# A change to a kernel

A Trainium2 kernel in Tile for eight cores. Each change is traced through the code before it is run; then its result is given, and at the end why.

## The inputs

From the reference program:

~~~python
kernel_name = 'mk_conv_attn_hybrid_d2_conv_nchw512_r2_44bffa'
~~~

The reference program's inputs, by name, type and shape, before any split over the cores:

~~~text
x: bfloat16 [4, 256, 32, 32]
L0_conv_wq: bfloat16 [32, 256]
L0_conv_wk: bfloat16 [32, 256]
L0_conv_wv: bfloat16 [256, 256]
L0_conv_gamma: bfloat16 [1]
L1_attn_gn_scale: bfloat16 [256]
L1_attn_gn_bias: bfloat16 [256]
L1_attn_w_qkv: bfloat16 [256, 768]
L1_attn_b_qkv: bfloat16 [768]
L1_attn_w_proj: bfloat16 [256, 256]
L1_attn_b_proj: bfloat16 [256]
L1_ffn_Wr: bfloat16 [256, 8]
L1_ffn_br: bfloat16 [8]
L1_ffn_W1: bfloat16 [8, 256, 1024]
L1_ffn_b1: bfloat16 [8, 1024]
L1_ffn_W2: bfloat16 [8, 1024, 256]
L1_ffn_b2: bfloat16 [8, 256]
~~~

## The kernel

This version passes the check below. Parts that the changes do not touch are left out, as marked.

~~~python
import numpy as np
from contextlib import ExitStack
from concourse import mybir, bass
from concourse.libnrt import PhysicalAddress, get_dma_mask_from_physical, logical_to_physical_core_id
from concourse.kernels.custom_comms.operand import DstId, remote_transfer
F32 = mybir.dt.float32
BF = mybir.dt.bfloat16
I32 = mybir.dt.int32
I16 = mybir.dt.int16
A = mybir.ActivationFunctionType
ALU = mybir.AluOpType
AX = mybir.AxisListType
PSUM = bass.MemoryType.PSUM
ET = mybir.EngineType
NG = 2
TG = 256
CAP = 64
NS = 8 * CAP
DEN_LO, DEN_HI = 1e-20, 1e34
def input_shard_spec():
    return {"x": (("core_a", "core_b"), None, None, None)}
def bc(ap, axis, n):
    u = ap.unsqueeze(axis)
    shp = list(u.shape)
    shp[axis] = n
    return u.to_broadcast(shp)
def phys_of(arm, logical):
    return logical_to_physical_core_id(logical, arm.node_id_4, trn_type="TRN2")
def send(arm, dst_phys, remote_sem, src, dst, one=False):
    pa = PhysicalAddress.from_phys(dst_phys)
    mask = get_dma_mask_from_physical(arm.pa.phys, dst_phys)
    return remote_transfer(
        dst_ids=[DstId(rid=pa.rid, pnc=pa.pnc)],
        dma_engine_mask=mask & -mask if one else mask,
        remote_sem=remote_sem.sem, src=src, dst=dst)
def n_engines(src_phys, dst_phys):
    return bin(get_dma_mask_from_physical(src_phys, dst_phys)).count("1")
def kernel(tc, ins, outs):
    nc = tc.nc
    ins = {k: v[tuple(slice(None) for _ in v.shape)] for k, v in ins.items()}
    pid = nc.sync.partition_id()
    half = pid % 2
    GROUP = [list(range(8))]
    with ExitStack() as es:
        cp = es.enter_context(tc.tile_pool(name="const", bufs=1))
        wk = es.enter_context(tc.tile_pool(name="work", bufs=2))
        pp = es.enter_context(tc.tile_pool(name="pbuf", bufs=4))
        l0cm = tc.tile_pool(name="l0", bufs=1)
        lp = l0cm.__enter__()
        psS = es.enter_context(tc.tile_pool(name="psS", bufs=2, space=PSUM))
        psA = es.enter_context(tc.tile_pool(name="psA", bufs=2, space=PSUM))
        psG = es.enter_context(tc.tile_pool(name="psG", bufs=2, space=PSUM))
        es.enter_context(tc.manual_schedule(engines={ET.PE, ET.Activation, ET.DVE, ET.SP}))
        def S():
            return psS.tile([128, 2, 512], F32, name="S", tag="S")
        def ACC(shape=(128, 512), dt=F32):
            return psA.tile(list(shape), dt, name="acc", tag="acc")
        def GEN(shape, dt=F32):
            return psG.tile(shape, dt, name="gen", tag="gen")
        cols = [0.0]
        def mm(out, lhsT, rhs, **kw):
            n = 1
            for d in rhs.shape[1:]:
                n *= d
            cols[0] += n * rhs.shape[0] / 128
            nc.tensor.matmul(out, lhsT, rhs, **kw)
        nc.scalar.preload_act_table_set("natural_log_exp_and_others")
        wqk_sb = cp.tile([64, 256], BF, name="wqk_sb")
        nc.scalar.dma_start(out=wqk_sb[0:32], in_=ins["L0_conv_wq"])
        nc.scalar.dma_start(out=wqk_sb[32:64], in_=ins["L0_conv_wk"])
        x_sb = lp.tile([128, 2, 1024], BF, name="x_sb")
# ... lines 72 to 74 left out
        wv_sb = cp.tile([128, 2, 256], BF, name="wv_sb")
        nc.sync.dma_start(out=wv_sb[:], in_=ins["L0_conv_wv"].rearrange("(t p) c -> p t c", p=128))
        gam = cp.tile([128, 1], BF, name="gam")
        nc.scalar.dma_start(out=gam[:], in_=ins["L0_conv_gamma"].unsqueeze(0).to_broadcast([128, 1]))
        wqkv_sb = lp.tile([128, 2, 768], BF, name="wqkv_sb")
        nc.sync.dma_start(out=wqkv_sb[:], in_=ins["L1_attn_w_qkv"].rearrange("(t p) c -> p t c", p=128))
        gns = cp.tile([128, 2], BF, name="gns")
        gnb = cp.tile([128, 2], BF, name="gnb")
        nc.sync.dma_start(out=gns[:], in_=ins["L1_attn_gn_scale"].rearrange("(t p) -> p t", p=128))
        nc.sync.dma_start(out=gnb[:], in_=ins["L1_attn_gn_bias"].rearrange("(t p) -> p t", p=128))
        bqc = cp.tile([128, 2, 4], BF, name="bqc")
# ... lines 86 to 89 left out
        wp_sb = cp.tile([128, 2, 256], BF, name="wp_sb")
        nc.sync.dma_start(out=wp_sb[:], in_=ins["L1_attn_w_proj"].rearrange("(t p) c -> p t c", p=128))
        bp_sb = cp.tile([128, 256], BF, name="bp_sb")
        nc.sync.dma_start(out=bp_sb[:], in_=ins["L1_attn_b_proj"].unsqueeze(0).to_broadcast([128, 256]))
        br_sb = cp.tile([128, 8], BF, name="br_sb")
        nc.sync.dma_start(out=br_sb[:], in_=ins["L1_ffn_br"].unsqueeze(0).to_broadcast([128, 8]))
        wr_sb = cp.tile([128, 2, 8], BF, name="wr_sb")
        nc.sync.dma_start(out=wr_sb[:], in_=ins["L1_ffn_Wr"].rearrange("(t p) c -> p t c", p=128))
        b1_sb = cp.tile([8, 1024], BF, name="b1_sb")
        nc.sync.dma_start(out=b1_sb[:], in_=ins["L1_ffn_b1"])
        b2bc = cp.tile([128, 4, 256], BF, name="b2bc")
        for r in range(2):
            nc.sync.dma_start(out=b2bc[64 * r:64 * r + 64], in_=ins["L1_ffn_b2"].rearrange("(p r) c -> r p c", r=2)[r].unsqueeze(0).to_broadcast([64, 4, 256]))
        W1 = [cp.tile([128, 2, 1024], BF, name=f"w1_{e}") for e in range(8)]
        W2 = [cp.tile([128, 8, 256], BF, name=f"w2_{e}") for e in range(8)]
        def load_w1(e):
            nc.sync.dma_start(out=W1[e][:], in_=ins["L1_ffn_W1"][e].rearrange("(t p) h -> p t h", p=128))
        def load_w2(e):
            nc.sync.dma_start(out=W2[e][:], in_=ins["L1_ffn_W2"][e].rearrange("(t p) c -> p t c", p=128))
        NEARLY = 5
        for e in range(NEARLY):
            load_w1(e)
        jmp = cp.tile([128, 128], F32, name="jmp")
        nc.gpsimd.iota(jmp[:], pattern=[[1, 128]], base=0, channel_multiplier=-1, allow_small_or_imprecise_dtypes=True)
        warm = cp.tile([128, 512], BF, name="warm")
        nc.vector.memset(warm[:], 0.0)
        onesb = cp.tile([128, 128], BF, name="onesb")
        nc.vector.memset(onesb[:], 1.0)
        eps5 = cp.tile([128, 1], F32, name="eps5")
        nc.vector.memset(eps5[:], 1e-5)
        identb = cp.tile([128, 128], BF, name="identb")
        nc.vector.tensor_scalar(identb[:], jmp[:], 0.0, None, op0=ALU.is_equal)
        identf = cp.tile([128, 128], F32, name="identf")
        nc.vector.tensor_scalar(identf[:], jmp[:], 0.0, None, op0=ALU.is_equal)
        v0 = lp.tile([128, 8, 257], BF, name="v0")
        nc.gpsimd.memset(v0[:, :, 256:257], 1.0)
        mhalf = cp.tile([128, 2], F32, name="mhalf")
        nc.gpsimd.memset(mhalf[:], -0.5)
        mone = cp.tile([128, 1], F32, name="mone")
        nc.gpsimd.memset(mone[:], -1.0)
        jg = cp.tile([128, 16, 8], I32, name="jg")
        nc.gpsimd.iota(jg[:], pattern=[[8, 16], [0, 8]], base=0, channel_multiplier=-1)
        jgf = cp.tile([128, 128], F32, name="jgf")
        nc.gpsimd.tensor_copy(jgf[:], jg[:].rearrange("p a b -> p (a b)"))
        U = cp.tile([128, 128], BF, name="U")
        nc.gpsimd.tensor_scalar(U[:], jmp[:], 0.0, None, op0=ALU.is_gt)
        v1 = cp.tile([128, 8, 8, 33], BF, name="v1")
        nc.gpsimd.memset(v1[:, :, :, 32:33], 1.0)
        g1 = cp.tile([128, 128], F32, name="g1")
        nc.gpsimd.tensor_scalar(g1[:], jgf[:], 0.0, 1.0 / 8192, op0=ALU.is_le, op1=ALU.mult)
        g2 = cp.tile([128, 128], F32, name="g2")
        nc.gpsimd.tensor_scalar(g2[:], jgf[:], -8.0, None, op0=ALU.is_gt)
        Gm = cp.tile([128, 128], F32, name="Gm")
        nc.gpsimd.tensor_tensor(Gm[:], g1[:], g2[:], op=ALU.mult)
        hm2 = cp.tile([128, 2], F32, name="hm2")
# ... lines 145 to 147 left out
        gnsf = cp.tile([128, 2], F32, name="gnsf")
        nc.gpsimd.tensor_copy(gnsf[:], gns[:])
        wru = lp.tile([128, 2, 3, 256], BF, name="wru")
        for k in range(2):
            nc.gpsimd.tensor_copy(wru[:, k].rearrange("p t (h d) -> p t h d", h=8), wqkv_sb[:, k].rearrange("p (h t d) -> p t h d", h=8, t=3))
        brb = cp.tile([128, 8], F32, name="brb")
        nc.gpsimd.tensor_copy(brb[:], br_sb[:])
        iot = cp.tile([128, NS], I16, name="iot")
        nc.gpsimd.iota(iot[:], pattern=[[1, NS]], base=1, channel_multiplier=0)
        eid = cp.tile([128, 8], F32, name="eid")
        nc.gpsimd.iota(eid[:], pattern=[[1, 8]], base=0, channel_multiplier=0, allow_small_or_imprecise_dtypes=True)
        off2 = cp.tile([128, 2, 8], F32, name="off2")
        nc.gpsimd.iota(off2[:], pattern=[[0, 2], [CAP, 8]], base=1, channel_multiplier=0, allow_small_or_imprecise_dtypes=True)
        pw = S()
        def dummy(n, i=0, w=512):
            for _ in range(n):
                mm(pw[:, i, 0:w], warm[:, 0:128], warm[:, 0:w], start=True, stop=True, skip_group_check=True)
# ... lines 165 to 168 left out
        wqT = cp.tile([128, 2, 4, 32], BF, name="wqT")
        wkT = cp.tile([128, 2, 4, 32], BF, name="wkT")
# ... lines 171 to 173 left out
        qT0 = lp.tile([128, 1024], BF, name="qT0")
        kT0 = lp.tile([128, 512], BF, name="kT0")
# ... lines 176 to 188 left out
        wvT = cp.tile([128, 2, 256], BF, name="wvT")
# ... lines 190 to 193 left out
        gamf = cp.tile([128, 1], F32, name="gamf")
        nc.vector.tensor_copy(gamf[:], gam[:])
        nc.vector.tensor_copy(qT0[:, 512:1024], gq1[:])
        def l0_scores(ip):
            s = S()
            for r in range(2):
                ib = 2 * ip + r
                rg = 32 * (ib % 4)
                mm(s[:, r], qT0[rg:rg + 32, ib * 128:(ib + 1) * 128], kT0[rg:rg + 32, :], start=True, stop=True)
            return s
        def l0_v(ip):
            g = GEN([128, 2, 256])
            for r in range(2):
                ib = 2 * ip + r
                for k in range(2):
                    mm(g[:, r], x_sb[:, k, ib * 128:(ib + 1) * 128], wvT[:, k], start=(k == 0), stop=(k == 1))
            nc.vector.tensor_scalar(v0[:, 2 * ip:2 * ip + 2, 0:256], g[:], gamf[:], None, op0=ALU.mult)
        P0 = [pp.tile([128, 2, 512], BF, name="P", tag="P") for _ in range(4)]
        os_ = [ACC(), ACC()]
        def l0_exp(ip, s):
            nc.scalar.activation(P0[ip][:], s[:], A.Exp)
        def l0_pv(jb, ip):
            for r in range(2):
                ib = 2 * ip + r
                mm(os_[jb][:, 0:257], P0[ip][:, r, jb * 128:(jb + 1) * 128], v0[:, ib], start=(ib == 0), stop=(ib == 7))
# ... lines 219 to 236 left out
        xT = lp.tile([128, 4, 256], BF, name="xT")
# ... lines 238 to 245 left out
        for jb in (2, 3):
            for ip in range(4):
                l0_pv(jb, ip)
        t0 = lp.tile([128, 4, 256], F32, name="t0")
        t1b = lp.tile([128, 4, 256], BF, name="t1b")
        sqt = lp.tile([128, 4, 256], BF, name="sqt")
        base = cp.tile([128, 4, 256], F32, name="base")
        junk = lp.tile([128, 256], BF, name="junk")
        sm, ss, den, deni, mean, msq, var, rl, rs, nm2, r1 = ([lp.tile([128, 2], F32, name=f"{n}{i}") for i in range(2)] for n in (
            "sm", "ss", "den", "deni", "mean", "msq", "var", "rl", "rs", "nm2", "r1"))
        def den_of(jb):
            i, c = jb // 2, slice(jb % 2, jb % 2 + 1)
            nc.vector.tensor_scalar(den[i][:, c], os_[jb][:, 256:257], 1e-30, None, op0=ALU.max)
        def rec_of(jb):
            i, c = jb // 2, slice(jb % 2, jb % 2 + 1)
            nc.vector.reciprocal(deni[i][:, c], den[i][:, c])
        def t0_of(jb):
            i, c = jb // 2, slice(jb % 2, jb % 2 + 1)
            nc.vector.scalar_tensor_tensor(t0[:, jb], os_[jb][:, 0:256], deni[i][:, c], xT[:, jb], op0=ALU.mult, op1=ALU.add, accum_out=sm[i][:, c])
        def sq_of(jb):
            i, c = jb // 2, slice(jb % 2, jb % 2 + 1)
            nc.scalar.activation(junk[:], t0[:, jb], A.Square, accum_out=ss[i][:, c])
        def mean_of(i):
            nc.vector.tensor_scalar(mean[i][:], sm[i][:], 1.0 / 256, None, op0=ALU.mult)
        def msq_of(i):
            nc.vector.tensor_tensor(msq[i][:], mean[i][:], mean[i][:], op=ALU.mult)
        def var_of(i):
            nc.vector.scalar_tensor_tensor(var[i][:], ss[i][:], 1.0 / 256, msq[i][:], op0=ALU.mult, op1=ALU.subtract)
        def rs_of(i):
            nc.scalar.activation(rl[i][:], var[i][:], A.Ln, bias=eps5[:])
            nc.scalar.activation(rs[i][:], rl[i][:], A.Exp, scale=-0.5)
        def t1_of(jb):
            i, c = jb // 2, slice(jb % 2, jb % 2 + 1)
            nc.vector.tensor_scalar(t1b[:, jb], t0[:, jb], mean[i][:, c], rs[i][:, c], op0=ALU.subtract, op1=ALU.mult)
        def sqt_of(jb):
            nc.vector.tensor_tensor(sqt[:, jb], t1b[:, jb], t1b[:, jb], op=ALU.mult)
# ... lines 282 to 307 left out
        bad0 = lp.tile([128, 4], BF, name="bad0")
        for i in range(2):
            hi = lp.tile([128, 2], F32, name=f"bhi{i}")
            lo = lp.tile([128, 2], F32, name=f"blo{i}")
# ... lines 312 to 317 left out
        flag0 = lp.tile([1, 1], I32, name="flag0")
# ... lines 319 to 333 left out
        hTo = cp.tile([128, 1024], BF, name="hTo")
        hTp = cp.tile([128, 1024], BF, name="hTp")
        sto = cp.tile([128, 4], F32, name="sto")
        stp = cp.tile([128, 4], F32, name="stp")
        pst = ACC()
        gT_ = [GEN([128, 512], BF), GEN([128, 512], BF)]
        def stat_mm(i, src, jb, first):
            for k in range(2):
                c = 2 * k + i
                mm(pst[:, c:c + 1], src[:, jb, k * 128:(k + 1) * 128], onesb[:, 0:1], start=(first and k == 0), stop=(jb == 3), skip_group_check=True)
        for jb in range(4):
# ... lines 345 to 349 left out
        for jb in range(4):
# ... lines 351 to 354 left out
        def slow_l0():
            with tc.tile_pool(name="slow0", bufs=1) as sp:
                sT = sp.tile([128, 1024], F32, name="sT")
                pe = sp.tile([128, 1024], BF, name="pe")
                pn = sp.tile([128, 1024], BF, name="pn")
                pT = sp.tile([128, 8, 128], BF, name="pT")
                av = sp.tile([128, 256], F32, name="av")
                mx = sp.tile([128, 512], F32, name="mx")
                df = sp.tile([128, 512], F32, name="df")
                nmx = sp.tile([128, 1], F32, name="nmx")
                ds = sp.tile([128, 1], F32, name="ds")
                rds = sp.tile([128, 1], F32, name="rds")
# ... lines 367 to 429 left out
        gate = cp.tile([128, 4], F32, name="gate")
        nc.sync.dma_start(out=gate[:], in_=stp[:])
        dummy(4)
        bqk = cp.tile([128, 6], F32, name="bqk")
        nc.vector.tensor_tensor(bqk[:].rearrange("p (g t) -> p g t", t=3), pb.rearrange("p (g t) -> p g t", t=3), bqc[:, :, 0:3], op=ALU.add)
        bqm = cp.tile([128, 1], F32, name="bqm")
        nc.vector.tensor_tensor(bqm[:], bqk[:, 0:1], hm2[:, 1:2], op=ALU.mult)
        wr3 = cp.tile([128, 2, 3, 256], BF, name="wr3")
# ... lines 438 to 446 left out
        gmu = cp.tile([128, 2, 2], F32, name="gmu")
        nc.vector.tensor_copy(gmu[:], ggv)
        gb_ = cp.tile([128, 2], F32, name="gb_")
        nc.vector.scalar_tensor_tensor(gb_[:], gmu[:, :, 0], -1.0, gmu[:, :, 0], op0=ALU.mult, op1=ALU.mult)
        gvar = cp.tile([128, 2], F32, name="gvar")
        nc.vector.tensor_tensor(gvar[:], gb_[:], gmu[:, :, 1], op=ALU.add)
        gl_ = cp.tile([128, 2], F32, name="gl_")
        nc.scalar.activation(gl_[:], gvar[:], A.Ln, bias=eps5[:])
        grs = cp.tile([128, 2], F32, name="grs")
        nc.scalar.activation(grs[:], gl_[:], A.Exp, scale=-0.5)
        dummy(5)
        hn = [cp.tile([128, 2, 512], BF, name=f"hn{i}") for i in range(2)]
        def norm_h(i, lo, n):
            for k in range(2):
                nc.vector.tensor_scalar(hn[i][:, k, lo:lo + n], (hTo, hTp)[i][:, k * 512 + lo:k * 512 + lo + n], gmu[:, k, 0:1], grs[:, k:k + 1], op0=ALU.subtract, op1=ALU.mult)
        norm_h(0, 0, 256)
        norm_h(0, 256, 256)
        base2 = cp.tile([128, 2, 4, 256], BF, name="base2")
        for jb in range(4):
            i, c = jb // 2, slice(jb % 2, jb % 2 + 1)
            nc.gpsimd.tensor_scalar(base[:, jb], t0[:, jb], r1[i][:, c], nm2[i][:, c], op0=ALU.mult, op1=ALU.add)
        qm = [cp.tile([128, 2, 512], BF, name=f"qm{g}") for g in range(2)]
        kT = [cp.tile([128, 1024], BF, name=f"kT{g}") for g in range(2)]
        def q_mm(g, lo, n, tile):
            for k in range(2):
                mm(tile[:, 0:n], wr3[:, k, 0, g * 128:(g + 1) * 128], hn[0][:, k, lo:lo + n], start=(k == 0), stop=(k == 1))
        def k_mm(g, ch, tile):
            for k in range(2):
                mm(tile[:], wr3[:, k, 1, g * 128:(g + 1) * 128], hn[ch][:, k], start=(k == 0), stop=(k == 1))
        def make_k(g, ch):
            gk = GEN([128, 512])
            k_mm(g, ch, gk)
            nc.vector.tensor_scalar(kT[g][:, ch * 512:(ch + 1) * 512], gk[:], bqk[:, 3 * g + 1:3 * g + 2], None, op0=ALU.add)
        def make_v(ip):
            g = GEN([128, 2, 256])
            for r in range(2):
                b = 2 * ip + r
                for k in range(2):
                    mm(g[:, r], hn[b // 4][:, k, (b % 4) * 128:(b % 4 + 1) * 128], wr3[:, k, 2], start=(k == 0), stop=(k == 1))
            nc.vector.tensor_copy(v1[:, 2 * ip:2 * ip + 2, :, 0:32], g[:].rearrange("p a (h d) -> p a h d", h=8))
# ... lines 487 to 503 left out
        SCALE = float(1.0 / np.sqrt(32.0))
        baseT = cp.tile([128, 2, 2, 512], BF, name="baseT")
        baseT32 = cp.tile([128, 2, 512], F32, name="baseT32")
        lb = cp.tile([128, 4, 8], F32, name="lb")
        b1T = cp.tile([128, 8, 8], BF, name="b1T")
        prow = cp.tile([128, 256], F32, name="prow")
        cm = cp.tile([128, 8], F32, name="cm")
        wrf = cp.tile([128, 2, 8], F32, name="wrf")
        wrc = cp.tile([128, 2, 8], F32, name="wrc")
        wr2 = cp.tile([128, 2, 2, 8], BF, name="wr2")
        wpT = cp.tile([128, 2, 256], BF, name="wpT")
        wpr = cp.tile([128, 2, 2, 8], BF, name="wpr")
        vbc = cp.tile([128, 2], BF, name="vbc")
        nc.gpsimd.tensor_copy(vbc[:], bqk[:].rearrange("p (g t) -> p g t", t=3)[:, :, 2])
        nc.gpsimd.tensor_copy(wrf[:], wr_sb[:])
        def prep():
            make_v(0)
            make_k(0, 1)
            yield
            make_v(1)
            yield
            gq = GEN([128, 512])
            q_mm(1, 0, 512, gq)
            qt = wk.tile([128, 512], BF, name="qt")
            nc.vector.tensor_scalar(qt[:], gq[:], bqk[:, 3:4], None, op0=ALU.add)
            for a in range(2):
                nc.gpsimd.tensor_scalar(qm[1][:, a], qt[:], hm2[:, a:a + 1], None, op0=ALU.mult)
            pbc = GEN([128, 256])
            for k in range(2):
                mm(pbc[:], vbc[:, k:k + 1].to_broadcast([128, 128]), wp_sb[:, k], start=(k == 0), stop=(k == 1))
            nc.vector.tensor_tensor(prow[:], pbc[:], bp_sb[:], op=ALU.add)
            for jb in range(4):
                nc.gpsimd.tensor_tensor(base[:, jb], base[:, jb], prow[:], op=ALU.add)
                nc.gpsimd.tensor_copy(base2[:, 0, jb], base[:, jb])
                nc.gpsimd.tensor_tensor(base2[:, 1, jb], base[:, jb], base2[:, 0, jb], op=ALU.subtract)
            yield
            make_v(2)
            pm = GEN([128, 8])
            for k in range(2):
                mm(pm[:], onesb[:], wr_sb[:, k], start=(k == 0), stop=(k == 1), skip_group_check=True)
            nc.vector.tensor_scalar(cm[:], pm[:], 1.0 / 256, None, op0=ALU.mult)
            nc.vector.tensor_tensor(wrc[:], wrf[:], bc(cm[:], 1, 2), op=ALU.subtract)
            nc.vector.tensor_copy(wr2[:, 0], wrc[:])
            nc.vector.tensor_tensor(wr2[:, 1], wrc[:], wr2[:, 0], op=ALU.subtract)
            yield
            make_k(1, 0)
            yield
            make_v(3)
            gw = GEN([128, 2, 256], BF)
            for k in range(2):
                for c in range(2):
                    nc.tensor.transpose(gw[:, c, k * 128:(k + 1) * 128], wp_sb[:, k, c * 128:(c + 1) * 128], identb[:])
            nc.vector.tensor_copy(wpT[:], gw[:])
            yield
            make_k(1, 1)
            yield
            pwr = GEN([128, 2, 8])
            for k in range(2):
# ... lines 562 to 566 left out
            gq = GEN([128, 512])
            q_mm(0, TG, TG, gq)
            for a in range(2):
                nc.vector.tensor_scalar(qm[0][:, a, TG:2 * TG], gq[:, 0:TG], bqk[:, 0:1], hm2[:, a:a + 1], op0=ALU.add, op1=ALU.mult)
            yield
            for i in range(2):
                for c in range(2):
                    gt = GEN([128, 512], BF)
                    for nb in range(4):
                        nc.tensor.transpose(gt[:, nb * 128:(nb + 1) * 128], base2[:, i, nb, c * 128:(c + 1) * 128], identb[:])
                    if i == 0:
                        nc.vector.tensor_scalar(baseT[:, i, c], gt[:], 0.0, None, op0=ALU.add)
                    else:
                        nc.vector.tensor_copy(baseT[:, i, c], gt[:])
                    yield
            nc.gpsimd.tensor_tensor(baseT32[:], baseT[:, 0], baseT[:, 1], op=ALU.add)
            pl = GEN([128, 4, 8])
            for nb in range(4):
                first = True
                for (i, j) in ((0, 0), (0, 1), (1, 0)):
                    for c in range(2):
                        mm(pl[:, nb], baseT[:, i, c, nb * 128:(nb + 1) * 128], wr2[:, j, c], start=first, stop=(i == 1 and c == 1), skip_group_check=True)
                        first = False
                if nb % 2:
                    if nb == 3:
                        nc.vector.tensor_copy(lb[:], pl[:])
                    yield
            gb = GEN([128, 8, 8], BF)
            for hb in range(8):
                nc.tensor.transpose(gb[:, hb], b1_sb[:, hb * 128:(hb + 1) * 128], identb[0:8, 0:8])
            nc.vector.tensor_copy(b1T[:], gb[:])
            yield
        G = [dict(t=t) for t in range(NG)]
        for t in range(NG):
            G[t]["att"] = cp.tile([128, 2, 256], BF, name=f"att{t}")
            G[t]["attT"] = cp.tile([128, 2, 256], BF, name=f"attT{t}")
            G[t]["t2"] = cp.tile([128, 2, 256], F32, name=f"t2_{t}")
            G[t]["t2T"] = cp.tile([128, 2, 256], F32, name=f"t2T_{t}")
            G[t]["DT"] = cp.tile([128, 4, 256], BF, name=f"DT{t}")
            G[t]["D"] = cp.tile([128, 2, NS], BF, name=f"D{t}")
            G[t]["xg"] = cp.tile([128, 2, NS], BF, name=f"xg{t}")
            G[t]["xt"] = cp.tile([128, 2, 256], BF, name=f"xt{t}")
            G[t]["oh"] = cp.tile([128, 2, 8], BF, name=f"oh{t}")
            G[t]["ob"] = cp.tile([128, 2, 256], BF, name=f"ob{t}")
        l0cm.__exit__(None, None, None)
        lp2 = es.enter_context(tc.tile_pool(name="late", bufs=1, reuse_waits="tile"))
        hpool = es.enter_context(tc.tile_pool(name="hpool", bufs=5, reuse_waits="tile"))
        hpre, gT = {}, {}
        every = lp2.tile([128, 7, 2, 2, 256], BF, name="every")
        rcs = cp.tile([128, 4, 2, 4], F32, name="rcs")
        bad = cp.tile([128, 36], BF, name="bad")
        def norm_group(t, g, ov):
            att = G[t]["att"]
            rc = rcs[:, 2 * t + g]
            nc.vector.reciprocal(rc, ov[:, :, :, 32])
            lo = wk.tile([128, 2, 4], F32, name="dlo")
            hi = wk.tile([128, 2, 4], F32, name="dhi")
            nc.gpsimd.tensor_scalar(lo[:], rc, 1.0 / DEN_LO, None, op0=ALU.is_gt)
            nc.gpsimd.tensor_scalar(hi[:], rc, 1.0 / DEN_HI, None, op0=ALU.is_lt)
            nc.gpsimd.tensor_tensor(bad[:, 8 * (2 * t + g):8 * (2 * t + g) + 8].rearrange("p (n h) -> p n h", n=2), lo[:], hi[:], op=ALU.add)
            for nb in range(2):
                nc.vector.tensor_tensor(att[:, nb, g * 128:(g + 1) * 128].rearrange("p (h d) -> p h d", h=4), ov[:, nb, :, 0:32], bc(rc[:, nb], 2, 32), op=ALU.mult)
        def att_T(t, k):
            ga = GEN([128, 256], BF)
            for nb in range(2):
                nc.tensor.transpose(ga[:, nb * 128:(nb + 1) * 128], G[t]["att"][:, nb, k * 128:(k + 1) * 128], identb[:])
            nc.vector.tensor_copy(G[t]["attT"][:, k], ga[:])
        def proj_mm(gp, gl, attT):
            for nb in range(2):
                for k in range(2):
                    mm(gp[:, nb], attT[:, k, nb * 128:(nb + 1) * 128], wp_sb[:, k], start=(k == 0), stop=(k == 1), skip_group_check=True)
            for nb in range(2):
                for k in range(2):
                    for i in range(2):
                        mm(gl[:, nb], attT[:, k, nb * 128:(nb + 1) * 128], wpr[:, i, k], start=(k == 0 and i == 0), stop=(k == 1 and i == 1), skip_group_check=True)
        def projT_mm(gpT, attT):
            for c in range(2):
                for k in range(2):
                    mm(gpT[:, c], wp_sb[:, k, c * 128:(c + 1) * 128], attT[:, k], start=(k == 0), stop=(k == 1), skip_group_check=True)
        def front(t):
            d = G[t]
            attT, t2, t2T, xt, oh = d["attT"], d["t2"], d["t2T"], d["xt"], d["oh"]
            att_T(t, 1)
            yield
            gp = GEN([128, 2, 256])
            gl = GEN([128, 2, 8])
            proj_mm(gp, gl, attT)
            mv = wk.tile([128, 2, 2], F32, name="fmv")
            rs = wk.tile([128, 2], F32, name="frs")
            bs = wk.tile([128, 2, 6], F32, name="fbs")
            for nb in range(2):
                nc.vector.tensor_tensor(t2[:, nb], gp[:, nb], base[:, 2 * t + nb], op=ALU.add)
            for nb in range(2):
                nc.vector.bn_stats(bs[:, nb], t2[:, nb])
            for nb in range(2):
                nc.vector.bn_aggr(mv[:, nb], bs[:, nb])
            la = wk.tile([128, 2, 8], F32, name="la")
            nc.vector.tensor_tensor(la[:], gl[:], lb[:, 2 * t:2 * t + 2], op=ALU.add)
            ve = wk.tile([128, 2], F32, name="ve")
            nc.vector.tensor_scalar(ve[:], mv[:, :, 1], 1e-5, None, op0=ALU.add)
            nc.gpsimd.tensor_tensor(rs[:], ve[:], mhalf[:], op=ALU.pow)
            for nb in range(2):
                nc.gpsimd.tensor_scalar(xt[:, nb], t2[:, nb], mv[:, nb, 0:1], rs[:, nb:nb + 1], op0=ALU.subtract, op1=ALU.mult)
            yield
            gpT = GEN([128, 2, 256])
            projT_mm(gpT, attT)
            nc.vector.tensor_tensor(t2T[:], gpT[:], baseT32[:, :, t * TG:(t + 1) * TG], op=ALU.add)
            yield
            lg = wk.tile([128, 2, 8], F32, name="lg")
            for nb in range(2):
                nc.vector.scalar_tensor_tensor(lg[:, nb], la[:, nb], rs[:, nb:nb + 1], brb[:], op0=ALU.mult, op1=ALU.add)
            m8 = wk.tile([128, 2, 8], F32, name="m8")
            i8 = wk.tile([128, 2, 8], mybir.dt.uint32, name="i8")
            for nb in range(2):
                nc.vector.max(m8[:, nb], lg[:, nb])
            for nb in range(2):
                nc.vector.max_index(i8[:, nb], m8[:, nb], lg[:, nb])
            nc.vector.tensor_tensor(oh[:], bc(eid[:], 1, 2), i8[:, :, 0:1].to_broadcast([128, 2, 8]), op=ALU.is_equal)
            yield
            main_slots(t)
            yield
            for k in range(2):
                gather_k(t, k, nc.vector)
                yield
        def rank_mm(gx, oh):
            mm(gx[:, :, 0], U[:], bc(oh[:, 0], 1, 2), start=True, stop=True, skip_group_check=True)
            mm(gx[:, :, 1], onesb[:], bc(oh[:, 0], 1, 2), start=True, stop=False, skip_group_check=True)
            mm(gx[:, :, 1], U[:], bc(oh[:, 1], 1, 2), start=False, stop=True, skip_group_check=True)
        def main_slots(t):
# ... lines 696 to 698 left out
            ohk = wk.tile([128, 2, 8], F32, name="ohk")
            nc.vector.scalar_tensor_tensor(ohk[:], gx[:, 0], float(CAP), oh[:], op0=ALU.is_lt, op1=ALU.mult)
            gx3 = wk.tile([128, 2, 8], F32, name="gx3")
            slot = wk.tile([128, 2], F32, name="slot")
            gxo = wk.tile([128, 2, 8], F32, name="gxo")
# ... lines 704 to 709 left out
        def gather_k(t, k, eng):
            d = G[t]
            g = GEN([128, NS])
            for nb in range(2):
                mm(g[:], d["xt"][:, nb, k * 128:(k + 1) * 128], d["D"][:, nb], start=(nb == 0), stop=(nb == 1))
            if eng is nc.scalar:
                nc.scalar.copy(d["xg"][:, k], g[:])
            else:
                nc.vector.tensor_copy(d["xg"][:, k], g[:])
        def DT_mm(t, bank):
            gd = bank
            for sb in range(4):
                for nb in range(2):
                    nc.tensor.transpose(gd[:, sb, nb * 128:(nb + 1) * 128], G[t]["D"][:, nb, sb * 128:(sb + 1) * 128], identb[:])
            return gd
        def make_DT(t, eng):
            d = G[t]
            gd = GEN([128, 4, 256], BF)
            for sb in range(4):
                for nb in range(2):
                    nc.tensor.transpose(gd[:, sb, nb * 128:(nb + 1) * 128], d["D"][:, nb, sb * 128:(sb + 1) * 128], identb[:])
            if eng is nc.scalar:
                nc.scalar.copy(d["DT"][:], gd[:])
            else:
                nc.vector.tensor_copy(d["DT"][:], gd[:])
        def w1_mm(t, e, g):
            for hb in range(8):
                for k in range(2):
                    mm(g[:, hb], W1[e][:, k, hb * 128:(hb + 1) * 128], G[t]["xg"][:, k, e * CAP:(e + 1) * CAP], start=(k == 0), stop=(k == 1), skip_group_check=True)
        def w1_one(t, e):
            g = GEN([128, 8, CAP])
            w1_mm(t, e, g)
            if e % 2 == 0:
                hpre[t, e // 2] = hpool.tile([128, 2, 8, CAP], BF, name="hpre", tag="hpre")
            nc.vector.tensor_tensor(hpre[t, e // 2][:, e % 2], g[:], bc(b1T[:, :, e], 2, CAP), op=ALU.add)
        def w1_all(t):
            for e in range(8):
                w1_one(t, e)
                w1_done.append(e)
                yield
        def gelu_pair(t, p):
            gT[t, p] = hpool.tile([128, 2, 8, CAP], BF, name="gT", tag="gT")
            nc.scalar.activation(gT[t, p][:], hpre[t, p][:], A.Gelu)
        def w2_pair(t, p, gy, first):
            for hb in range(8):
                for r in range(2):
                    e = 2 * p + r
                    mm(gy[64 * r:64 * r + 64, :], gT[t, p][:, r, hb], W2[e][:, hb], start=(hb == 0 and first), stop=(hb == 7), skip_group_check=True)
        def y_pair(t, p, Y, gz):
            for c in range(2):
                mm(gz[:, c], Y[:, c * 128:(c + 1) * 128], G[t]["DT"][:, p], start=(p == 0 and c == 0), stop=(p == 3), skip_group_check=True)
        def finish_group(t, gz):
            d = G[t]
            for c in range(2):
                nc.vector.tensor_tensor(d["ob"][:, c], gz[:, c], d["t2T"][:, c], op=ALU.add)
        steps = [(t, g, m) for t in range(NG) for g in range(2) for m in range(8)]
        def scores(i, n=0):
            t, g, m = steps[i]
            s = S()
            w = min(512, int(n - cols[0] - 512))
            if w >= 64:
                mm(s[:, 1, 0:w], warm[:, 0:128], warm[:, 0:w], start=True, stop=True, skip_group_check=True)
            cols[0] = 0.0
            for b in range(2):
                mm(s[:, b].rearrange("p (a n) -> p a n", a=2), kT[g][64 * b:64 * b + 64, m * 128:(m + 1) * 128], qm[g][64 * b:64 * b + 64, :, t * TG:(t + 1) * TG], start=True, stop=True, skip_group_check=True)
            return s
        pend = [scores(0), scores(1)]
        fill = []
        w1_done = []
        def run_fill(n=1):
            for _ in range(n):
                while fill:
                    try:
                        next(fill[0])
                        break
                    except StopIteration:
                        fill.pop(0)
        def spaced(gen, gaps):
            for n in gaps:
                next(gen, None)
                for _ in range(n):
                    yield
            yield from gen
        fill.append(prep())
        def pv(i, P):
            t, g, m = steps[i]
            if m == 0:
                acc = ACC()
                ovs[t, g] = acc[:, 0:264].rearrange("p (n h d) -> p n h d", n=2, h=4)
            for h in range(4):
                for nb in range(2):
                    mm(ovs[t, g][:, nb, h], P[:, h, nb * 128:(nb + 1) * 128], v1[:, m, 4 * g + h], start=(m == 0 and h == 0 and nb == 0), stop=(m == 7 and h == 3 and nb == 1), skip_group_check=True)
        ovs = {}
        prev = None
        for i, (t, g, m) in enumerate(steps):
            P = pp.tile([128, 4, TG], BF, name="P", tag="P")
# ... lines 806 to 813 left out
            if i in (10, 27):
                att_T(t, 0)
            if i != 16:
                run_fill()
            if i + 2 < len(steps):
                pend.append(scores(i + 2, 950))
            prev = P
        pv(len(steps) - 1, prev)
        Ys = [[lp2.tile([128, 256], BF, name=f"Y{t}{p}") for p in range(4)] for t in range(NG)]
        def w2_Y(t, p):
            gy = ACC()
            w2_pair(t, p, gy[:, 0:256], True)
            nc.vector.tensor_tensor(Ys[t][p][:], gy[:, 0:256], b2bc[:, p], op=ALU.add)
        def w1_pair(t, p):
            d = G[t]
            s = S()
            sv = s[:].rearrange("p r (a b) -> p r a b", a=8)
            for r in range(2):
                w1_mm(t, 2 * p + r, sv[:, r])
            hpre[t, p] = hpool.tile([128, 2, 8, CAP], BF, name="hpre", tag="hpre")
            nc.vector.tensor_tensor(hpre[t, p][:], sv, bc(b1T[:, :, 2 * p:2 * p + 2].rearrange("p h e -> p e h"), 3, CAP), op=ALU.add)
            gelu_pair(t, p)
        norm_group(1, 1, ovs[1, 1])
        d = G[1]
        attT, t2, t2T, xt, oh = d["attT"], d["t2"], d["t2T"], d["xt"], d["oh"]
        first_left = len(w1_done) // 2 * 2
        npair = first_left // 2
        for p in range(npair):
            gelu_pair(0, p)
        dt0 = DT_mm(0, ACC([128, 4, 256], BF))
        sa = S()
        sav = sa[:].rearrange("p r (a b) -> p r a b", a=8)
        w1_mm(0, 6, sav[:, 0])
        att_T(1, 1)
        w1_mm(0, 7, sav[:, 1])
        hpre[0, 3] = hpool.tile([128, 2, 8, CAP], BF, name="hpre", tag="hpre")
        def hpre_half(r):
            nc.vector.tensor_tensor(hpre[0, 3][:, r], sav[:, r], bc(b1T[:, :, 6 + r], 2, CAP), op=ALU.add)
        gp = GEN([128, 2, 256])
        gl = GEN([128, 2, 8])
        proj_mm(gp, gl, attT)
        hpre_half(0)
        mv = wk.tile([128, 2, 2], F32, name="fmv")
        rs = wk.tile([128, 2], F32, name="frs")
        bs = wk.tile([128, 2, 6], F32, name="fbs")
        for nb in range(2):
            nc.vector.tensor_tensor(t2[:, nb], gp[:, nb], base[:, 2 + nb], op=ALU.add)
        for nb in range(2):
            nc.vector.bn_stats(bs[:, nb], t2[:, nb])
        for nb in range(2):
            nc.vector.bn_aggr(mv[:, nb], bs[:, nb])
        ve = wk.tile([128, 2], F32, name="ve")
        nc.vector.tensor_scalar(ve[:], mv[:, :, 1], 1e-5, None, op0=ALU.add)
        nc.gpsimd.tensor_tensor(rs[:], ve[:], mhalf[:], op=ALU.pow)
        la = wk.tile([128, 2, 8], F32, name="la")
# ... lines 869 to 875 left out
        gpT = ACC()
        gpTv = gpT[:].rearrange("p (c n) -> p c n", c=2)
# ... lines 878 to 880 left out
        lg = wk.tile([128, 2, 8], F32, name="lg")
        for nb in range(2):
            nc.vector.scalar_tensor_tensor(lg[:, nb], la[:, nb], rs[:, nb:nb + 1], brb[:], op0=ALU.mult, op1=ALU.add)
        m8 = wk.tile([128, 2, 8], F32, name="m8")
        i8 = wk.tile([128, 2, 8], mybir.dt.uint32, name="i8")
        for nb in range(2):
            nc.vector.max(m8[:, nb], lg[:, nb])
        for nb in range(2):
# ... lines 889 to 892 left out
        w2_pair(0, 2, sbv[:, 2], True)
        def Y0_add(p):
            nc.vector.tensor_tensor(Ys[0][p][:], sbv[:, p] if p < 3 else gy3[:, 0:256], b2bc[:, p], op=ALU.add)
        pf1 = sa[0:1, 0, 0:36]
        mm(pf1, onesb[:, 0:1], bad[:], start=True, stop=True, skip_group_check=True)
        flag1 = cp.tile([1, 1], I32, name="flag1")
        fl1 = cp.tile([1, 1], F32, name="fl1")
        nc.vector.tensor_reduce(fl1[:], pf1, axis=AX.X, op=ALU.add)
        nc.vector.tensor_copy(flag1[:], fl1[:])
        Y0_add(0)
        Y0_add(1)
        gather_k(1, 0, nc.vector)
        gather_k(1, 1, nc.scalar)
        Y0_add(2)
        gy3 = ACC()
        w2_pair(0, 3, gy3[:, 0:256], True)
        nc.vector.tensor_tensor(t2T[:], gpTv, baseT32[:, :, TG:2 * TG], op=ALU.add)
        Y0_add(3)
        unsafe1 = nc.values_load(flag1[0:1, 0:1], engines=(ET.PE, ET.Activation, ET.DVE, ET.Pool, ET.SP), min_val=0, max_val=128 * 36 * 2)
        def slow_path():
            with tc.tile_pool(name="slow", bufs=1) as sp:
                kx = [hn[hh][:].rearrange("p k n -> p (k n)") for hh in range(2)]
                qf = base2[:].rearrange("p i b c -> p (i b c)")
                w1e, w2e = W1[0], W2[0]
                t2, t2c, aT, xt, oh = G[0]["t2"], G[1]["t2"], G[0]["attT"], G[0]["xt"], G[0]["oh"]
                hm4 = sp.tile([128, 4], F32, name="hm4")
                nc.gpsimd.memset(hm4[:], 0.0)
# ... lines 920 to 925 left out
                atts, pe, pT = (pp.tile([128, 1024], BF, name="P", tag="P") for _ in range(3))
                pT = pT[:].rearrange("p (q n) -> p q n", q=8)
                qh = sp.tile([128, 128], BF, name="qh")
                mx = sp.tile([128, 1], F32, name="mx")
                ds_ = sp.tile([128, 1], F32, name="ds_")
                rds = sp.tile([128, 1], F32, name="rds")
                with tc.For_i(0, 4) as nb, tc.For_i(0, 8) as h:
# ... lines 933 to 941 left out
                    for hh in range(2):
                        gt = GEN([128, 4, 128], BF)
                        for q in range(4):
                            nc.tensor.transpose(gt[:, q], pe[:, (4 * hh + q) * 128:(4 * hh + q + 1) * 128], identb[:])
                        nc.vector.tensor_copy(pT[:, 4 * hh:4 * hh + 4], gt[:])
                    o = ACC()
                    for q in range(8):
                        mm(o[:, 0:32], pT[:, q], v1[:, q].rearrange("p h d -> p (h d)")[:, bass.ds(h * 33, 32)], start=(q == 0), stop=(q == 7))
                    nc.vector.tensor_scalar(atts[:, bass.ds(nb * 256 + h * 32, 32)], o[:, 0:32], rds[:], None, op0=ALU.mult)
                t2s = sp.tile([128, 1024], F32, name="t2s")
                mv = sp.tile([128, 2, 2], F32, name="mv")
                bs = sp.tile([128, 2, 6], F32, name="bs")
                la = sp.tile([128, 2, 8], F32, name="la")
                lg = sp.tile([128, 2, 8], F32, name="lg")
                ve = sp.tile([128, 2], F32, name="ve")
                rs = sp.tile([128, 2], F32, name="rs")
                m8 = sp.tile([128, 2, 8], F32, name="m8")
                i8 = sp.tile([128, 2, 8], mybir.dt.uint32, name="i8")
                rk = sp.tile([128, 2, 8], F32, name="rk")
                rcur = sp.tile([128, 1], F32, name="rcur")
                slot = sp.tile([128, 2], F32, name="slot")
                De = sp.tile([128, 2, CAP], BF, name="De")
                xge = sp.tile([128, 2, CAP], BF, name="xge")
                b2e = sp.tile([CAP, 256], BF, name="b2e")
                hp, ge = (G[0]["xg"][:, k].rearrange("p (a b) -> p a b", a=8) for k in range(2))
                ye = sp.tile([CAP, 256], BF, name="ye")
                dte = sp.tile([CAP, 256], BF, name="dte")
                basef = base[:].rearrange("p a b -> p (a b)")
                lbf = lb[:].rearrange("p a b -> p (a b)")
                with tc.For_i(0, 2) as t:
# ... lines 972 to 977 left out
                    gl = GEN([128, 2, 8])
                    proj_mm(gp, gl, aT)
                    nc.vector.tensor_tensor(t2[:].rearrange("p a b -> p (a b)"), gp[:].rearrange("p a b -> p (a b)"), basef[:, bass.ds(t * 512, 512)], op=ALU.add)
                    for nb in range(2):
                        nc.vector.bn_stats(bs[:, nb], t2[:, nb])
                        nc.vector.bn_aggr(mv[:, nb], bs[:, nb])
                    nc.vector.tensor_tensor(la[:].rearrange("p a b -> p (a b)"), gl[:].rearrange("p a b -> p (a b)"), lbf[:, bass.ds(t * 16, 16)], op=ALU.add)
                    nc.vector.tensor_scalar(ve[:], mv[:, :, 1], 1e-5, None, op0=ALU.add)
                    nc.gpsimd.tensor_tensor(rs[:], ve[:], mhalf[:], op=ALU.pow)
                    gpT = GEN([128, 2, 256])
                    projT_mm(gpT, aT)
                    nc.vector.tensor_tensor(t2c[:], gpT[:], baseT32[:, :, bass.ds(t * TG, TG)], op=ALU.add)
                    for nb in range(2):
# ... lines 991 to 993 left out
                        nc.vector.max_index(i8[:, nb], m8[:, nb], lg[:, nb])
                    nc.vector.tensor_tensor(oh[:], bc(eid[:], 1, 2), i8[:, :, 0:1].to_broadcast([128, 2, 8]), op=ALU.is_equal)
                    gr = GEN([128, 2, 8])
                    mm(gr[:, 0], U[:], oh[:, 0], start=True, stop=True, skip_group_check=True)
# ... lines 998 to 1001 left out
                    with tc.For_i(0, TG // CAP):
                        with tc.For_i(0, 8) as e:
# ... lines 1004 to 1026 left out
                            for nb in range(2):
                                nc.tensor.transpose(gd[:, nb * 128:(nb + 1) * 128], De[:, nb], identb[:])
                            nc.vector.tensor_copy(dte[:], gd[:])
                            gz = GEN([128, 2, 256])
                            for c in range(2):
                                mm(gz[:, c], ye[:, c * 128:(c + 1) * 128], dte[:], start=True, stop=True, skip_group_check=True)
                            nc.vector.tensor_tensor(t2c[:], t2c[:], gz[:], op=ALU.add)
                        nc.vector.tensor_scalar(rcur[:], rcur[:], float(CAP), None, op0=ALU.subtract)
                    nc.vector.tensor_copy(t2s[:, bass.ds(t * 512, 512)], t2c[:].rearrange("p a b -> p (a b)"))
                for t in range(NG):
                    nc.vector.tensor_copy(G[t]["t2T"][:].rearrange("p a b -> p (a b)"), t2s[:, t * 512:(t + 1) * 512])
                for z in (G[1]["xg"], G[1]["D"], G[0]["DT"], *Ys[0]):
# ... lines 1039 to 1041 left out
        gz0 = ACC()
        gz0v = gz0[:].rearrange("p (c n) -> p c n", c=2)
        for p in range(4):
            y_pair(0, p, Ys[0][p], gz0v)
        w1_pair(1, 0)
        w1_pair(1, 1)
# ... lines 1048 to 1079 left out
~~~

## The check

Each version is built for the chip and then run in the instruction-level simulator with its race detector on. The run must end, and the outputs must be finite and agree with the reference within bounds. A version can fail by a data race, a semaphore race, a deadlock, NaN or inf, wrong values, a read of memory that it has not written, or a refusal by the build. The simulator fills memory that was never written with NaN and refuses most reads of bytes that still belong to an earlier tile. Tile gives a tile its slot at its first write; tiles of one tag take their slots in the order in which the code first writes them, while other ready work may be reordered; a deadlock over slots is found when the kernel is built.

## Change 1, to the kernel above

~~~diff
--- before.py
+++ after.py
@@ -528,16 +528,23 @@
             nc.vector.tensor_scalar(qt[:], gq[:], bqk[:, 3:4], None, op0=ALU.add)
             for a in range(2):
                 nc.gpsimd.tensor_scalar(qm[1][:, a], qt[:], hm2[:, a:a + 1], None, op0=ALU.mult)
+            yield
+            make_v(2)
+            yield
+            make_k(1, 0)
+            yield
+            make_v(3)
+            yield
             pbc = GEN([128, 256])
             for k in range(2):
                 mm(pbc[:], vbc[:, k:k + 1].to_broadcast([128, 128]), wp_sb[:, k], start=(k == 0), stop=(k == 1))
             nc.vector.tensor_tensor(prow[:], pbc[:], bp_sb[:], op=ALU.add)
             for jb in range(4):
-                nc.gpsimd.tensor_tensor(base[:, jb], base[:, jb], prow[:], op=ALU.add)
+                nc.vector.tensor_tensor(base[:, jb], base[:, jb], prow[:], op=ALU.add)
                 nc.gpsimd.tensor_copy(base2[:, 0, jb], base[:, jb])
+            for jb in range(4):
                 nc.gpsimd.tensor_tensor(base2[:, 1, jb], base[:, jb], base2[:, 0, jb], op=ALU.subtract)
             yield
-            make_v(2)
             pm = GEN([128, 8])
             for k in range(2):
                 mm(pm[:], onesb[:], wr_sb[:, k], start=(k == 0), stop=(k == 1), skip_group_check=True)
@@ -545,17 +552,18 @@
             nc.vector.tensor_tensor(wrc[:], wrf[:], bc(cm[:], 1, 2), op=ALU.subtract)
             nc.vector.tensor_copy(wr2[:, 0], wrc[:])
             nc.vector.tensor_tensor(wr2[:, 1], wrc[:], wr2[:, 0], op=ALU.subtract)
-            yield
-            make_k(1, 0)
-            yield
-            make_v(3)
+            make_k(1, 1)
+            yield
             gw = GEN([128, 2, 256], BF)
             for k in range(2):
                 for c in range(2):
                     nc.tensor.transpose(gw[:, c, k * 128:(k + 1) * 128], wp_sb[:, k, c * 128:(c + 1) * 128], identb[:])
             nc.vector.tensor_copy(wpT[:], gw[:])
             yield
-            make_k(1, 1)
+            gq = GEN([128, 512])
+            q_mm(0, TG, TG, gq)
+            for a in range(2):
+                nc.vector.tensor_scalar(qm[0][:, a, TG:2 * TG], gq[:, 0:TG], bqk[:, 0:1], hm2[:, a:a + 1], op0=ALU.add, op1=ALU.mult)
             yield
             pwr = GEN([128, 2, 8])
             for k in range(2):
@@ -564,10 +572,10 @@
                         mm(pwr[:, k], wpT[:, c, k * 128:(k + 1) * 128], wr2[:, i, c], start=(c == 0 and i == 0), stop=(c == 1 and i == 1), skip_group_check=True)
             nc.vector.tensor_copy(wpr[:, 0], pwr[:])
             nc.vector.tensor_tensor(wpr[:, 1], pwr[:], wpr[:, 0], op=ALU.subtract)
-            gq = GEN([128, 512])
-            q_mm(0, TG, TG, gq)
-            for a in range(2):
-                nc.vector.tensor_scalar(qm[0][:, a, TG:2 * TG], gq[:, 0:TG], bqk[:, 0:1], hm2[:, a:a + 1], op0=ALU.add, op1=ALU.mult)
+            gb = GEN([128, 8, 8], BF)
+            for hb in range(8):
+                nc.tensor.transpose(gb[:, hb], b1_sb[:, hb * 128:(hb + 1) * 128], identb[0:8, 0:8])
+            nc.vector.tensor_copy(b1T[:], gb[:])
             yield
             for i in range(2):
                 for c in range(2):
@@ -587,14 +595,7 @@
                     for c in range(2):
                         mm(pl[:, nb], baseT[:, i, c, nb * 128:(nb + 1) * 128], wr2[:, j, c], start=first, stop=(i == 1 and c == 1), skip_group_check=True)
                         first = False
-                if nb % 2:
-                    if nb == 3:
-                        nc.vector.tensor_copy(lb[:], pl[:])
-                    yield
-            gb = GEN([128, 8, 8], BF)
-            for hb in range(8):
-                nc.tensor.transpose(gb[:, hb], b1_sb[:, hb * 128:(hb + 1) * 128], identb[0:8, 0:8])
-            nc.vector.tensor_copy(b1T[:], gb[:])
+            nc.vector.tensor_copy(lb[:], pl[:])
             yield
         G = [dict(t=t) for t in range(NG)]
         for t in range(NG):
@@ -766,7 +767,7 @@
         def scores(i, n=0):
             t, g, m = steps[i]
             s = S()
-            w = min(512, int(n - cols[0] - 512))
+            w = min(512, int(n - cols[0]))
             if w >= 64:
                 mm(s[:, 1, 0:w], warm[:, 0:128], warm[:, 0:w], start=True, stop=True, skip_group_check=True)
             cols[0] = 0.0
@@ -811,9 +812,9 @@
                     norm_group(tl, gl_, ovs[tl, gl_])
                     if (tl, gl_) == (0, 1):
                         fill += [spaced(front(0), (1, 1, 1, 2, 2)), w1_all(0)]
-            if i in (10, 27):
+            if i in (10, 26):
                 att_T(t, 0)
-            if i != 16:
+            if i not in (16, 31):
                 run_fill()
             if i + 2 < len(steps):
                 pend.append(scores(i + 2, 950))
@@ -836,23 +837,25 @@
         norm_group(1, 1, ovs[1, 1])
         d = G[1]
         attT, t2, t2T, xt, oh = d["attT"], d["t2"], d["t2T"], d["xt"], d["oh"]
-        first_left = len(w1_done) // 2 * 2
-        npair = first_left // 2
-        for p in range(npair):
-            gelu_pair(0, p)
-        dt0 = DT_mm(0, ACC([128, 4, 256], BF))
+        gelu_pair(0, 0)
+        gelu_pair(0, 1)
+        w1_5 = GEN([128, 8, CAP])
+        w1_mm(0, 5, w1_5)
+        att_T(1, 1)
+        nc.vector.tensor_tensor(hpre[0, 2][:, 1], w1_5[:], bc(b1T[:, :, 5], 2, CAP), op=ALU.add)
+        gelu_pair(0, 2)
         sa = S()
         sav = sa[:].rearrange("p r (a b) -> p r a b", a=8)
         w1_mm(0, 6, sav[:, 0])
-        att_T(1, 1)
-        w1_mm(0, 7, sav[:, 1])
         hpre[0, 3] = hpool.tile([128, 2, 8, CAP], BF, name="hpre", tag="hpre")
         def hpre_half(r):
             nc.vector.tensor_tensor(hpre[0, 3][:, r], sav[:, r], bc(b1T[:, :, 6 + r], 2, CAP), op=ALU.add)
         gp = GEN([128, 2, 256])
         gl = GEN([128, 2, 8])
         proj_mm(gp, gl, attT)
+        w1_mm(0, 7, sav[:, 1])
         hpre_half(0)
+        dt0 = DT_mm(0, ACC([128, 4, 256], BF))
         mv = wk.tile([128, 2, 2], F32, name="fmv")
         rs = wk.tile([128, 2], F32, name="frs")
         bs = wk.tile([128, 2, 6], F32, name="fbs")
@@ -906,8 +909,6 @@
         Y0_add(2)
         gy3 = ACC()
         w2_pair(0, 3, gy3[:, 0:256], True)
-        nc.vector.tensor_tensor(t2T[:], gpTv, baseT32[:, :, TG:2 * TG], op=ALU.add)
-        Y0_add(3)
         unsafe1 = nc.values_load(flag1[0:1, 0:1], engines=(ET.PE, ET.Activation, ET.DVE, ET.Pool, ET.SP), min_val=0, max_val=128 * 36 * 2)
         def slow_path():
             with tc.tile_pool(name="slow", bufs=1) as sp:
@@ -944,7 +945,7 @@
                         for q in range(4):
                             nc.tensor.transpose(gt[:, q], pe[:, (4 * hh + q) * 128:(4 * hh + q + 1) * 128], identb[:])
                         nc.vector.tensor_copy(pT[:, 4 * hh:4 * hh + 4], gt[:])
-                    o = ACC()
+                    o = s[:, 0]
                     for q in range(8):
                         mm(o[:, 0:32], pT[:, q], v1[:, q].rearrange("p h d -> p (h d)")[:, bass.ds(h * 33, 32)], start=(q == 0), stop=(q == 7))
                     nc.vector.tensor_scalar(atts[:, bass.ds(nb * 256 + h * 32, 32)], o[:, 0:32], rds[:], None, op0=ALU.mult)
@@ -984,9 +985,9 @@
                     nc.vector.tensor_tensor(la[:].rearrange("p a b -> p (a b)"), gl[:].rearrange("p a b -> p (a b)"), lbf[:, bass.ds(t * 16, 16)], op=ALU.add)
                     nc.vector.tensor_scalar(ve[:], mv[:, :, 1], 1e-5, None, op0=ALU.add)
                     nc.gpsimd.tensor_tensor(rs[:], ve[:], mhalf[:], op=ALU.pow)
-                    gpT = GEN([128, 2, 256])
-                    projT_mm(gpT, aT)
-                    nc.vector.tensor_tensor(t2c[:], gpT[:], baseT32[:, :, bass.ds(t * TG, TG)], op=ALU.add)
+                    gr2 = GEN([128, 2, 256])
+                    projT_mm(gr2, aT)
+                    nc.vector.tensor_tensor(t2c[:], gr2[:], baseT32[:, :, bass.ds(t * TG, TG)], op=ALU.add)
                     for nb in range(2):
                         nc.vector.tensor_scalar(xt[:, nb], t2[:, nb], mv[:, nb, 0:1], rs[:, nb:nb + 1], op0=ALU.subtract, op1=ALU.mult)
                         nc.vector.scalar_tensor_tensor(lg[:, nb], la[:, nb], rs[:, nb:nb + 1], brb[:], op0=ALU.mult, op1=ALU.add)
@@ -1033,12 +1034,16 @@
                             nc.vector.tensor_tensor(t2c[:], t2c[:], gz[:], op=ALU.add)
                         nc.vector.tensor_scalar(rcur[:], rcur[:], float(CAP), None, op0=ALU.subtract)
                     nc.vector.tensor_copy(t2s[:, bass.ds(t * 512, 512)], t2c[:].rearrange("p a b -> p (a b)"))
-                for t in range(NG):
-                    nc.vector.tensor_copy(G[t]["t2T"][:].rearrange("p a b -> p (a b)"), t2s[:, t * 512:(t + 1) * 512])
-                for z in (G[1]["xg"], G[1]["D"], G[0]["DT"], *Ys[0]):
+                nc.vector.tensor_copy(G[0]["t2T"][:].rearrange("p a b -> p (a b)"), t2s[:, 0:512])
+                nc.vector.tensor_copy(baseT32[:, :, TG:2 * TG], t2s[:, 512:1024].rearrange("p (k n) -> p k n", k=2))
+                for z in (gpT, gy3):
+                    nc.vector.memset(z[:], 0.0)
+                for z in (G[1]["xg"], G[1]["D"], G[0]["DT"], *Ys[0][0:3]):
                     nc.gpsimd.memset(z[:], 0.0)
         with tc.If(unsafe1 > 0):
             slow_path()
+        Y0_add(3)
+        nc.vector.tensor_tensor(t2T[:], gpTv, baseT32[:, :, TG:2 * TG], op=ALU.add)
         gz0 = ACC()
         gz0v = gz0[:].rearrange("p (c n) -> p c n", c=2)
         for p in range(4):
~~~

### Trace

1. The hunks, in the diff's order.
- prep: v2, k(1,0), v3 and k(1,1) move earlier; the `base` add goes from gpsimd to vector; the `base2[:, 1]` loop is split off; the `qm[0]` second half and `b1T` move earlier; `lb` is copied once after the `nb` loop. All use tag gen (two PSUM slots).
- scores: filler width becomes `n - cols[0]`, written to `s[:, 1]`.
- Main loop: att_T at 26 instead of 27; run_fill is also skipped at 31.
- Tail: the computed `npair` becomes fixed gelu pairs 0 and 1, a new `w1_5` GEN tile, and gelu pair 2; `w1_mm(0, 7, ...)` and `dt0` move later.
- `t2T` add and `Y0_add(3)` move after the If, so `gpT` and `gy3` (tag acc, two slots) stay live across it.
- slow_path: `o = s[:, 0]`, local gpT renamed `gr2`, new copy into `baseT32`, vector memsets of `gpT` and `gy3`, memset of only `Ys[0][0:3]`.

2. Does each moved prep piece still precede its readers? The new yields give these segments: 1 v0+k(0,1); 2 v1; 3 q(1); 4 v2; 5 k(1,0); 6 v3; 7 prow/base; 8 pm/wr2+k(1,1); 9 wpT; 10 qm[0]; 11 wpr+b1T; 12 to 15 baseT; 16 lb. Trip i runs segment i+1.
- Step 8 (g=1, m=0) is scored at i=6; it needs qm[1] (i=2) and kT[1] chunk 0 (i=4).
- Step 12 is scored at i=10; kT[1] chunk 1 is made at i=7.
- Step 16 (t=1, g=0) is scored at i=14; qm[0] columns 256 to 511 are made at i=9.
- The pv call inside the loop is left out. Even if pv(4) and pv(6) ran at i=4 and i=6, before that trip's fill, v2 is there from i=3 and v3 from i=5.
Every reader comes after its writer in the text, so Tile has the true dependency.

3. Within prep, `wpr` (segment 11) reads `wpT` (9) and `wr2` (8). The `baseT` transposes at i=11 read `base2` from i=6. Splitting the `base2[:, 1]` loop changes no operand: `base[:, jb]` and `base2[:, 0, jb]` are not altered between. The vector add has SBUF F32 operands starting at partition 0, legal there; `base` comes from an earlier gpsimd op, and that cross-engine edge is Tile's to make. Nothing in that gpsimd op waits on the new vector add, so no cycle forms.

4. `pl` now completes in one segment. Each `start=first` clears the bank's written-bits, as the Trainium skill's PSUM page states, but not data. Group nb=0 is finished before nb=1 starts, and so on to nb=3, so no unfinished partial sum loses its bits. The copy to `lb` is outside the loop and follows all four groups; its first reader is front at i=18.

5. Is `hpre[0, 2]` half-filled exactly as the fixed tail assumes? The count decides this.
- Trips 0 to 15 use the 16 prep yields. i=16 is skipped.
- At i=17 prep ends, is popped, and spaced(front) gets call 1. With gaps (1, 1, 1, 2, 2): calls 1 to 3 run segments 1 to 3, call 4 segment 4, call 5 idles, call 6 main_slots, call 7 idles, calls 8 and 9 are the two gathers.
- Call 10, at i=26, exhausts front and reaches w1_all with e=0. Then i=27 gives e=1, 28 e=2, 29 e=3, 30 e=4. i=31 is skipped.
So e=0 to 4 are done: pairs 0 and 1 are whole, and `hpre[0, 2]` exists with row 0 from e=4. The tail adds row 1 by e=5, then 6 and 7. The append of fill is in partly hidden code, but `(tl, gl_) == (0, 1)` is met when step 15's pv closes; if that were at i=15 rather than 16, prep would still be at the head. The count fits exactly.

6. att_T at i=26 has t=1 and k=0, so it reads the g=0 half of att[1]. Step 23 closes the (1, 0) group by i=24, two trips earlier. Closed by the norm_group order.

7. Filler: w is at most 512, one F32 bank in `s[:, 1]`. The real matmul with `start=True` follows on the same queue, and the PSUM page has matmuls complete in program order. `warm` is memset. No stale filler value remains.

8. GEN in the tail: `w1_5` is 8*64*4 = 2048 bytes, one bank; `ga` takes the other slot. The vector queue copies `ga`, then adds `w1_5` into `hpre[0, 2][:, 1]`, freeing both for `gp` and `gl`. Neither vector operation waits on a later tensor instruction. gelu pair 2 follows the add. `w1_mm(0, 7, ...)` writes the second bank of `sa` while `hpre_half(0)` reads the first; the second half's call is left out.

9. ACC slots: ovs[1,0] and ovs[1,1] hold slots 0 and 1; dt0 takes 0, gpT 1, gy3 0. dt0 still precedes gpT in the text, and its evacuation lies in left-out lines. gz0 needs gy3 or gpT read; `Y0_add(3)` and that `t2T` add now stand just before gz0. Would the slow path starve on acc with both slots held? The printed `o = ACC()` was the use that could, and it is now `s[:, 0]`. The definition of `s` is left out; the surrounding exp loop reads its scores before `pe` is transposed, so reuse is ordered by dependencies.

10. Slow-path values. `gpT` inside is no longer assigned in the printed lines, so `(gpT, gy3)` names the outer tiles. Vector F32 memsets into PSUM are legal. Afterwards `t2T` = 0 + `baseT32[:, :, 256:512]`, which holds t2s columns 512 to 1023 viewed as (2, 256): the same layout as `t2c`. `Ys[0][3]` becomes 0 + b2bc, finite, and meets a zero DT. G[0]'s t2T is copied as before. The loop that reads `baseT32` has finished before the overwrite.

11. On the fast path, no printed line between the old and new place of the two adds reads `Ys[0][3]` or group 1's `t2T`; y_pair(0, 3) comes after `Y0_add(3)`. Whether a hidden line still names `npair` or `first_left` cannot be told.

12. Weighing: the riskiest new access is the fixed read of `hpre[0, 2]`, closed by the count of five fills by i=30. Holding both acc slots over the If is second, closed by `o = s[:, 0]` as far as printed. No fault is found, so a pass is the forecast, with residual risk in the hidden slow-path and tail lines.

Verdict before the run: it passes the check (chance of passing: 83 in 100).

### Result

The version passed the check.

## Why change 1 passed

A near version deadlocked:

~~~text
concourse.bass_interp.DeadlockException: Deadlock detected!
Tile gen_3318 (needed by I-3288, BassTileLoopBlock from kernel.py::1003) is waiting for a slot of tag 'gen' (without tag= or offset=, a tile's tag is its name) of pool 'psG' (bufs=2); only 1 of that tag's slots is held (by gen_3267), but this control-flow block can't start until as many are free as its body uses.
If the tiles on a line above must be live at the same time, raise bufs= for their tag or give some of them another tag.
Core 0, ins I-3360, InstTensorCopy from kernel.py::1036 deadlocked waiting for instruction I-3358, InstTensorTensor from kernel.py::1034 to complete in instruction I-3360
[cut]
~~~

From that version to this one:

~~~diff
--- before.py
+++ after.py
@@ -946,5 +946,5 @@
                             nc.tensor.transpose(gt[:, q], pe[:, (4 * hh + q) * 128:(4 * hh + q + 1) * 128], identb[:])
                         nc.vector.tensor_copy(pT[:, 4 * hh:4 * hh + 4], gt[:])
-                    o = GEN([128, 512])
+                    o = s[:, 0]
                     for q in range(8):
                         mm(o[:, 0:32], pT[:, q], v1[:, q].rearrange("p h d -> p (h d)")[:, bass.ds(h * 33, 32)], start=(q == 0), stop=(q == 7))
@@ -986,7 +986,7 @@
                     nc.vector.tensor_scalar(ve[:], mv[:, :, 1], 1e-5, None, op0=ALU.add)
                     nc.gpsimd.tensor_tensor(rs[:], ve[:], mhalf[:], op=ALU.pow)
-                    gpT = GEN([128, 2, 256])
-                    projT_mm(gpT, aT)
-                    nc.vector.tensor_tensor(t2c[:], gpT[:], baseT32[:, :, bass.ds(t * TG, TG)], op=ALU.add)
+                    gr2 = GEN([128, 2, 256])
+                    projT_mm(gr2, aT)
+                    nc.vector.tensor_tensor(t2c[:], gr2[:], baseT32[:, :, bass.ds(t * TG, TG)], op=ALU.add)
                     for nb in range(2):
                         nc.vector.tensor_scalar(xt[:, nb], t2[:, nb], mv[:, nb, 0:1], rs[:, nb:nb + 1], op0=ALU.subtract, op1=ALU.mult)
~~~

It holds because the slow path no longer binds the name `gpT`. `for z in (gpT, gy3):` with its memset therefore reaches the outer tiles, both from `ACC()`, whose values are read after the If.

In the near version `gpT = GEN([128, 2, 256])` inside `slow_path` made the name local, so that memset, placed after the t loop, became the last use of a gen tile written inside the loop. A tile's release depends on all its accessors (from the language), so the slot stayed held through the inner loops.

The message says a loop block can start only when as many gen slots are free as its body uses. `psG` has two, and one was held by gen_3267. The message does not name the variable, but the two versions differ only at `o` and at this `gpT`, and `o` is last read inside its own earlier loop, so the slot that the repair frees is that of `gpT`. The waiting gen_3318 belongs to that loop, whose printed body has `gd` and `gz`. `gr2` ends with its add into `t2c`, before that loop.

The other differing line, `o = s[:, 0]`, stands in the earlier nb/h loop and does not outlive it, so it does not account for the slot held here. Like the near version's `GEN`, it keeps `o` off acc, whose two slots `gpT` and `gy3` hold. The near version's local name would also have left the outer `gpT` uncleared (not run). Tile reports the deadlock while building, so nothing reached a chip.

The trace in hindsight. The forecast was right. Step 10 decided it: it saw that `gpT` is no longer assigned inside and names the outer tile, but it drew only the value consequence, not the gen slot that a local name would hold; step 12 then ranked the fill count and the acc slots above it. Recounted: prep has 16 yields, call 1 of front falls at i=17, call 10 at i=26, and e=0 to 4 are done by i=30, as step 5 says. Step 1's "move earlier" holds only for the order in the text: counted in yields, v2, k(1,0) and v3 keep their segments 4, 5 and 6, k(1,1) goes from segment 7 to 8 and the second half of `qm[0]` from 8 to 10, and only `b1T` runs earlier, in 11 instead of 15. Steps 6 and 9 rested on left-out lines (norm_group's trip, the definition of `s`), and step 9's slot numbers are assumed. The result settles step 11's doubt about `npair` and `first_left`, and that the acc slots held over the If do not deadlock.

To carry over. When a Tile change makes a helper use an outer tile after a loop, check that the helper does not assign the same name: a PSUM tile made in the loop and used after it keeps its slot and can starve an inner loop block that needs all of its tag's slots.
